# A change to a kernel

A Trainium2 kernel in raw Bass. Each change is traced through the code before it is run; then its result is given, and at the end why.

## The inputs

From the reference program:

~~~python
kernel_name = 'mk_macaron_d1_jaxref_r8_41ccc1'
~~~

The reference program's inputs, by name, type and shape:

~~~text
L0_attn_x: float32 [1, 2048, 128]
L0_attn_W_kv: float32 [128, 32]
L0_attn_g_kv: float32 [32]
L0_attn_W_kdec: float32 [32, 128]
L0_attn_W_vdec: float32 [32, 128]
L0_attn_W_q: float32 [128, 64]
L0_attn_W_qdec: float32 [64, 128]
L0_attn_W_krope: float32 [128, 512]
L0_attn_W_qrope: float32 [64, 512]
L0_attn_W_o: float32 [128, 128]
L0_ffn_Wqkv: float32 [6, 128, 3072]
L0_ffn_q_scale: float32 [6, 64]
L0_ffn_k_scale: float32 [6, 64]
L0_ffn_Wo: float32 [6, 1024, 128]
L0_ffn_ln_g: float32 [6, 128]
L0_ffn_ln_b: float32 [6, 128]
L0_ffn_W1: float32 [6, 128, 682]
L0_ffn_b1: float32 [6, 682]
L0_ffn_W2: float32 [6, 341, 128]
L0_ffn_b2: float32 [6, 128]
~~~

## The kernel

This version passes the check below. Parts that the changes do not touch are left out, as marked.

~~~python
from contextlib import ExitStack
import numpy as np
import concourse.bass as bass
from concourse import mybir
class NormBuffers:
    def __init__(self, M, V, src, xc, sq, ve, rs, dg):
        self.M, self.V, self.src, self.xc, self.sq, self.ve, self.rs, self.dg = M, V, src, xc, sq, ve, rs, dg
ALU = mybir.AluOpType
ACT = mybir.ActivationFunctionType
F32 = mybir.dt.float32
BF16 = mybir.dt.bfloat16
X = mybir.AxisListType.X
P = 128
T = 2048
TILES = T // P
DEPTH = 6
HEADS = 16
DH = 64
WIN = 32
HU = 4
# ... lines 21 to 26 stand in the diff
GT = T // G
NEG = -1.0e30
LN_EPS = 1e-5
QR, KR, CD, RD = 64, 32, 8, 32
QD = CD + RD
# ... lines 32 to 43 stand in the diff
    " wl_in wl_zero wl_slots lat_ready lat_sq lat_q lat_ms lat_mse lat_pow lat_diag lat_rs lat_spread lat_kv v_mm v_copied"
    " a_ready b_ready ra_ready rb_ready rope_ready"
    " q_roped sel_ready sc_ready row_max row_top row_neg row_exp ptl_ready ptl_even ptl_odd pv_part ol_copied ol_summed"
    " ol_rec ol_normed"
    " lo_tr lo_copied lo_mm lo_added"
)
def tables():
    f = np.float32
    half = np.arange(0, DH, 2, dtype=f)
    inv = (f(1.0) / (f(10000.0) ** (half / f(DH)))).astype(f)
    t = np.arange(T, dtype=f)
    fr = (t[:, None] * inv[None, :]).astype(f)
    fr = np.concatenate([fr, fr], -1)
    base = ((half + f(0.4 * DH)) / f(1.4 * DH)).astype(f)
    base = np.concatenate([base, base])
    local = (np.arange(T) % P - P // 2) / (WIN // 2)
# ... lines 60 to 77 stand in the diff
    e2 = np.concatenate([fr2, fr2], -1)
    ac, as_ = np.zeros((P, T)), np.zeros((P, T))
    sg2 = np.concatenate([-np.ones(RD // 2), np.ones(RD // 2)])
    for h in range(2):
        ac[64 * h:64 * h + RD] = np.cos(e2).T
        ac[64 * h + RD:64 * h + QD] = 1.0
        as_[64 * h:64 * h + RD] = (np.sin(e2) * sg2).T
    out = dict(ident=np.eye(P), wc=wc, ws=ws, carry=carry, wmask=wmask, causal=causal, ac=ac, as_=as_)
    return {k: np.ascontiguousarray(v, dtype=f) for k, v in out.items()}
def macaron_kernel(nc, i, c, out):
    with ExitStack() as ctx:
        def sb(name, shape, dt=F32):
            return ctx.enter_context(nc.sbuf_tensor(name, shape, dt))
        z = {n: ctx.enter_context(nc.semaphore(n)) for n in SEMAPHORES.split()}
        x_res = sb("x_res", [P, T])
        x_a = sb("x_a", [P, 1 + T + P])
# ... lines 94 to 100 stand in the diff
        ones_w = sb("ones_w", [P, P])
        neg_half = sb("neg_half", [P, 2 * HU])
        zeros = sb("zeros", [P, P])
        x_dram = i["L0_attn_x"].rearrange("a (n p) d -> p (a n) d", p=P)
        out_dram = out.rearrange("a (n p) d -> p (a n) d", p=P)
        load_input(nc, z, c, x_dram, x_res, x_a, x_b, ident, ident_h, wmask, causal, carry_f, mean_w, ones_w, neg_half, zeros)
        outer_norm(nc, z, "na", 0, x_res, x_a, ident, mean_w, ones_w, neg_half)
        window_stack(nc, z, i, c, 0, G, x_a, x_b, ident, ident_h, wmask, carry_f, mean_w, ones_w, neg_half, zeros)
        mix(nc, z, 0, x_res, x_a)
        n1 = G + DEPTH * G
        outer_norm(nc, z, "nb", n1, x_res, x_a, ident, mean_w, ones_w, neg_half)
        latent_attention(nc, z, i, c, x_res, x_a, x_b, ident, ident_h, causal, ones_w, neg_half, zeros)
        outer_norm(nc, z, "nc", n1 + G, x_res, x_a, ident, mean_w, ones_w, neg_half)
        window_stack(nc, z, i, c, 1, n1 + 2 * G, x_a, x_b, ident, ident_h, wmask, carry_f, mean_w, ones_w, neg_half, zeros)
        mix(nc, z, 1, x_res, x_a)
        store_output(nc, z, out_dram, x_res, ident)
# ... lines 117 to 123 stand in the diff
        @block.sync
        def _(sp):
            sp.dma_start(ident[:, :], c["ident"]).then_inc(z["const_in"], 16)
            for n in range(G):
                sp.dma_start(x_tok[:, 4 * n:4 * n + 4, :], x_dram[:, 4 * n:4 * n + 4, :]).then_inc(z["x_in"], 16)
            sp.dma_start(wmask_f[:, :, :], c["wmask"]).then_inc(z["const_in"], 16)
            sp.dma_start(causal_f[:, :], c["causal"]).then_inc(z["const_in"], 16)
            sp.dma_start(carry_f[:, :], c["carry"]).then_inc(z["const_in"], 16)
        @block.gpsimd
        def _(pool):
            nc.gpsimd.memset(mean_w[:, :], 1.0 / P).then_inc(z["consts_ready"], 1)
            nc.gpsimd.memset(neg_half[:, :], -0.5).then_inc(z["x_a_ready"], 1)
            nc.gpsimd.memset(ones_w[:, :], 1.0).then_inc(z["consts_ready"], 1)
            nc.gpsimd.memset(zeros[:, :], 0.0).then_inc(z["consts_ready"], 1)
            nc.gpsimd.memset(x_a[:, :], 0.0).then_inc(z["consts_ready"], 1)
            nc.gpsimd.memset(x_b[:, 0:1], 0.0).then_inc(z["consts_ready"], 1)
        @block.tensor
        def _(pe):
            pe.wait_ge(z["const_in"], 64)
            for n in range(G):
# ... lines 144 to 146 left out
                for m in range(4):
                    mm = pe.transpose(tp[:, n % 2, m * P:(m + 1) * P], x_tok[:, 4 * n + m, :], ident[:, :])
# ... lines 149 to 152 left out
            nc.vector.tensor_copy(ident_h[:, :], ident[:, :]).then_inc(z["consts_ready"], 1)
            nc.vector.tensor_copy(wmask[:, :, :], wmask_f[:, :, :]).then_inc(z["consts_ready"], 1)
            nc.vector.tensor_copy(causal[:, :], causal_f[:, :]).then_inc(z["consts_ready"], 1)
# ... lines 156 to 162 left out
def norm_var(nc, z, pe, b, mean_w, q, n):
# ... lines 164 to 166 left out
    for m in range(GT // P):
        mm = pe.matmul(b.V[:, m:m + 1], b.sq(n)[:, m * P:(m + 1) * P], mean_w[:, 0:1], start=True, stop=True)
# ... lines 169 to 199 left out
def outer_norm(nc, z, tag, q0, x_res, x_a, ident, mean_w, ones_w, neg_half):
    with ExitStack() as st:
# ... lines 202 to 204 left out
        ps = st.enter_context(nc.psum_tensor(f"{tag}_ps", [P, 2, GT], F32))
# ... lines 206 to 228 left out
        def _(dve):
            for n in range(G + 1):
                if n < G:
                    norm_centre(nc, z, dve, b, q0 + n, n)
                if n >= 1:
# ... lines 234 to 237 left out
                    nc.vector.tensor_tensor(x_a[:, 1 + m * GT:1 + (m + 1) * GT], b.xc(m), b.V, ALU.mult).then_inc(z["ln_scaled"], 1)
def window_stack(nc, z, i, c, k, q0, x_a, x_b, ident, ident_h, wmask, carry_f, mean_w, ones_w, neg_half, zeros):
    with ExitStack() as st:
        def sb(name, shape, dt=F32):
            return st.enter_context(nc.sbuf_tensor(f"{name}_{k}", shape, dt))
        w_qkv = sb("w_qkv", [P, 3, HEADS * DH])
# ... lines 244 to 248 left out
        qk_sw = sb("qk_sw", [P, 2, DH])
        wcos = sb("wcos", [P, TILES + 1, 2, DH])
        wsin = sb("wsin", [P, TILES + 1, 2, DH])
        tab_c = sb("tab_c", [P, 2, 2, DH])
        tab_s = sb("tab_s", [P, 2, 2, DH])
        xs = sb("xs", [P, 2, P])
        QK = 2 * HU * DH
# ... lines 256 to 263 stand in the diff
        qkt = sb("qkt", [P, 8, 4, KEYS])
# ... lines 265 to 275 stand in the diff
        fsmall = sb("fsmall", [P, 2, GT // P])
        fdg = sb("fdg", [P, GT // P, P])
        fsc = sb("fsc", [P, GT])
        hm = sb("hm", [P, 4, GT])
        ps = st.enter_context(nc.psum_tensor(f"ps_{k}", [P, 8, 512], F32))
        fb = NormBuffers(
            M=ps[:, 0, :], V=ps[:, 1, :], src=lambda n: f2["src"][:, n % 2, :],
# ... lines 283 to 291 stand in the diff
            with eng.Fori(1, TILES // 2) as pair:
                for s in range(8):
                    slot(s, pair, "steady")
            for s in range(8):
                slot(s, TILES // 2, "last")
        def clock(L, s, pair, part):
            def live(lag):
                return {"first": s >= lag, "steady": True, "last": s < lag}[part]
            def had(lag, back):
                return part != "first" or s - lag - back >= 0
            def done(lag, back=0):
                return (L + L0) * UNITS + pair * 8 + (s - lag - back + 1)
            return live, had, done
        def tile_no(L, s, pair):
            return (L + L0) * (TILES + 1) + pair * 2 + (s // UT + 1)
        def tiles_out(L, s, pair):
            return (L + L0) * TILES + pair * 2 + (s - LAG_Y - (UT - 1)) // UT + 1
        block = st.enter_context(nc.Block())
        @block.sync
        def _(sp):
            sp.dma_start(wcos[:, 0:TILES], c["wc"]).then_inc(z["const_in"], 16)
            sp.dma_start(wsin[:, 0:TILES], c["ws"]).then_inc(z["const_in"], 16)
            hf = DH // 2
            def attention_weights(L):
                sp.dma_start(w_qkv[:, :, :], i["L0_ffn_Wqkv"][bass.ds(L, 1)].rearrange("a p (t n) -> p (a t) n", t=3)).then_inc(z["wa_in"], 16)
                sp.dma_start(w_o[:, :, :], i["L0_ffn_Wo"][bass.ds(L, 1)].rearrange("a (c p) n -> p (a c) n", p=P)).then_inc(z["wa_in"], 16)
            def attention_scales(L):
                for q, name in enumerate(("L0_ffn_q_scale", "L0_ffn_k_scale")):
                    row = i[name][bass.ds(L, 1)]
                    sp.dma_start(qk_sc[:, q, :], row.to_broadcast([P, DH])).then_inc(z["wa_in"], 16)
                    sp.dma_start(qk_sw[:, q, 0:hf], row[:, hf:DH].to_broadcast([P, hf])).then_inc(z["wa_in"], 16)
                    sp.dma_start(qk_sw[:, q, hf:DH], row[:, 0:hf].to_broadcast([P, hf])).then_inc(z["wa_in"], 16)
            def feed_forward_weights(L):
                sp.dma_start(w_1[:, :], i["L0_ffn_W1"][bass.ds(L, 1)].rearrange("a p n -> p (a n)")).then_inc(z["wf_in"], 16)
                whole = 2 * P
                sp.dma_start(w_2[:, 0:2, :], i["L0_ffn_W2"][bass.ds(L, 1), 0:whole].rearrange("a (c p) n -> p (a c) n", p=P)).then_inc(z["wf_in"], 16)
                sp.dma_start(w_2[0:INNER - whole, 2, :], i["L0_ffn_W2"][bass.ds(L, 1), whole:INNER].rearrange("a p n -> p (a n)")).then_inc(z["wf_in"], 16)
                with nc.allow_non_contiguous_dma(reason="vectors onto partitions"):
                    for q, name in enumerate(("L0_ffn_ln_g", "L0_ffn_ln_b", "L0_ffn_b2")):
                        sp.dma_start(vec[:, q:q + 1], i[name][bass.ds(L, 1)].rearrange("a p -> p a")).then_inc(z["wf_in"], 16)
                    for q in range(2):
# ... lines 333 to 352 stand in the diff
            pool.wait_ge(z["const_in"], 64 + 32 * (k + 1))
            with pool.Fori(0, DEPTH) as L:
                def scaled_tables(tile, par):
                    flat = lambda t: t[:, bass.ds(tile, 1)].rearrange("p a q d -> p (a q) d")
                    nc.gpsimd.tensor_tensor(tab_c[:, par], flat(wcos), qk_sc[:, :, :], ALU.mult).then_inc(z["tab_ready"], 1)
                    nc.gpsimd.tensor_tensor(tab_s[:, par], flat(wsin), qk_sw[:, :, :], ALU.mult).then_inc(z["tab_ready"], 1)
                pool.wait_ge(z["wa_in"], (L + L0 + 1) * WA)
# ... lines 360 to 395 stand in the diff
        @block.tensor
        def _(pe):
            pe.wait_ge(z["consts_ready"], 8 + 4 * (k + 1))
            with pe.Fori(0, DEPTH) as L:
                pe.wait_ge(z["wa_in"], (L + L0 + 1) * WA)
                pe.wait_ge(z["x_a_ready"], (L + L0) * G + 1)
                def slot(s, pair, part):
                    live, had, done = clock(L, s, pair, part)
                    if live(0):
                        u = s % UT
# ... lines 406 to 423 stand in the diff
                            pe.wait_ge(z["exped"], done(LAG_S, 1))
                        else:
                            pe.wait_ge(z["exped"], (L + L0 + 1) * UNITS)
                        base = (s - LAG_Y - (UT - 1)) % 8
                        for m in range(2 * UT):
                            mm = pe.matmul(ps[:, 2, 384:512], w_o[:, m, :], ots[:, base + m // 2, m % 2, :],
                                           start=(m == 0), stop=(m == 2 * UT - 1))
                        mm.then_inc(z["y_ready"], 1)
                    if live(LAG_S):
                        n = (s - LAG_S) % 8
                        pe.wait_ge(z["tr_read"], done(LAG_S))
                        if had(LAG_S, 1):
                            pe.wait_ge(z["exped"], done(LAG_S, 1))
# ... lines 437 to 488 stand in the diff
                pe.wait_ge(z["wf_in"], (g + 1) * WF)
                pe.wait_ge(z["x_b_ready"], (g + 1) * TILES)
                q1 = q0 + L * G
                def mean(n):
                    pe.wait_ge(z["sh_lo"], g * G + (n + 1))
                    pe.wait_ge(z["sh_hi"], g * G + (n + 1))
                    norm_mean(nc, z, pe, fb, mean_w, q1 + n, n)
                def up(n, m):
                    j = 3 * n + m
                    lo, w = CH[m]
# ... lines 499 to 525 left out
                    if n + 1 < G:
                        norm_spread(nc, z, pe, fb, ones_w, q1 + n + 1, n + 1)
                    down(n, 2)
        @block.scalar
        def _(act):
# ... lines 531 to 584 stand in the diff
                def shift(n):
                    act.wait_ge(z["x_b_ready"], g * TILES + 4 * (n + 1))
                    if n >= 2:
                        act.wait_ge(z["ln_centred"], q1 + (n - 1))
                    nc.scalar.copy(f2["src"][0:64, n % 2, :], x_b[0:64, 1 + n * GT:1 + (n + 1) * GT]).then_inc(z["sh_lo"], 1)
                def gelu(n, m):
# ... lines 591 to 595 left out
                    nc.scalar.activation(f2["gl"][0:w, j % 2, :], ps[0:w, 4 + j % 2, :], ACT.Gelu,
                                         bias=vec[0:w, 6 + m:7 + m]).then_inc(z["gelu_ready"], 1)
# ... lines 598 to 607 left out
                    if n + 2 < G:
                        shift(n + 2)
        @block.vector
        def _(dve):
# ... lines 612 to 636 stand in the diff
                        if had(LAG_P, 2):
# ... lines 638 to 654 stand in the diff
                        if had(LAG_S, 2):
                            dve.wait_ge(z["negated"], done(LAG_S, 2))
                        m = mx[:, n % 2].rearrange("p (r b) -> p b r", b=2)
                        nc.vector.tensor_reduce(m, scores, X, ALU.max).then_inc(z["maxed"], 1)
                    if live(LAG_Y) and (s - LAG_Y) % UT == UT - 1:
                        dve.wait_ge(z["y_ready"], tiles_out(L, s, pair))
                        tile = pair * 2 + (s - LAG_Y - (UT - 1)) // UT
                        cols = bass.ds(tile * P + 1, P)
# ... lines 663 to 678 stand in the diff
                        shifted(pair * 2 + (s // UT + 1), (s // UT + 1) % 2)
                def shifted(tile, par):
                    nc.vector.tensor_copy(xs[0:64, par, :], x_a[0:64, bass.ds(tile * P + 1, P)]).then_inc(z["xs_ready"], 1)
                    nc.vector.tensor_copy(xs[64:P, par, :], x_a[64:P, bass.ds(tile * P, P)]).then_inc(z["xs_ready"], 1)
                dve.wait_ge(z["x_a_ready"], (L + L0) * G + 1)
# ... lines 684 to 688 left out
                def affine(n):
# ... lines 690 to 692 left out
                    nc.vector.scalar_tensor_tensor(fsc[:, :], fb.xc(n), vec[:, 0:1], fb.V, ALU.mult, ALU.mult).then_inc(z["ln_scaled"], 1)
# ... lines 694 to 741 left out
def store_output(nc, z, out_dram, x_res, ident):
    with ExitStack() as st:
        o_tok = st.enter_context(nc.sbuf_tensor("o_tok", [P, TILES, P], F32))
        tp = st.enter_context(nc.psum_tensor("turned_out", [P, 2, GT], F32))
        block = st.enter_context(nc.Block())
        @block.tensor
        def _(pe):
            for n in range(G):
                if n >= 2:
                    pe.wait_ge(z["out_ready"], n - 1)
                for m in range(4):
                    t = 4 * n + m
                    mm = pe.transpose(tp[:, n % 2, m * P:(m + 1) * P], x_res[:, t * P:(t + 1) * P], ident[:, :])
# ... lines 755 to 766 left out
def latent_attention(nc, z, i, c, x_res, x_a, x_b, ident, ident_h, causal, ones_w, neg_half, zeros):
    VW = CD + 1
    with ExitStack() as st:
        def sb(name, shape, dt=F32):
            return st.enter_context(nc.sbuf_tensor(name, shape, dt))
# ... lines 772 to 778 left out
        ws = {n: sb("ws_" + n, [t.shape[0], 2, 64]) for n, t in wa.items()}
# ... lines 780 to 793 left out
        RX = 8
# ... lines 795 to 806 left out
        ps = st.enter_context(nc.psum_tensor("ps_l", [P, 8, 512], F32))
        scale = 1.0 / float(np.sqrt(np.float32(QD)))
# ... lines 809 to 829 left out
        def _(sp):
# ... lines 831 to 839 left out
            hf = RD // 2
# ... lines 841 to 887 left out
        def _(pe):
            pe.wait_ge(z["wl_in"], WL)
            pe.wait_ge(z["wl_zero"], WZ - 2)
            for n in range(G):
# ... lines 892 to 901 left out
                for m in range(GT // P):
                    mm = pe.matmul(ps[:, 2, m:m + 1], lsq[:, m * P:(m + 1) * P], mean_kv[:, 0:1], start=True, stop=True)
# ... lines 904 to 906 left out
            for n in range(G):
# ... lines 908 to 910 left out
                for m in range(4):
                    t = 4 * n + m
                    mm = pe.matmul(ps[:, 4 + n % 2, m * P:(m + 1) * P], kvc[:, t * P:(t + 1) * P], wl_v[:, :], start=True, stop=True)
# ... lines 914 to 916 left out
            def rope(pair, j, half):
                w, n = items[j]
                first = isinstance(pair, int)
                cols = slice(1 + n * GT, 1 + (n + 1) * GT)
                flat = lambda t: t[:, :, :].rearrange("p h d -> p (h d)")
                if half == "a":
# ... lines 923 to 926 left out
                    if w == "q":
                        mm = pe.matmul(ps[:, 7, :], flat(ws["q"]), qc[:, n * GT:(n + 1) * GT], start=True, stop=True)
                    else:
                        pe.matmul(ps[:, 7, :], flat(ws["k"]), x_a[:, cols], start=True, stop=False)
                        mm = pe.matmul(ps[:, 7, :], flat(ws["kc"]), kvc[:, n * GT:(n + 1) * GT], start=False, stop=True)
                    mm.then_inc(z["a_ready"], 1)
                else:
                    pe.wait_ge(z["ra_ready"], pair * len(items) + (j + 1))
                    if w == "q":
                        mm = pe.matmul(ps[:, 7, :], flat(ws["qr"]), qc[:, n * GT:(n + 1) * GT], start=True, stop=True)
                    else:
                        mm = pe.matmul(ps[:, 7, :], flat(ws["kr"]), x_a[:, cols], start=True, stop=True)
                    mm.then_inc(z["b_ready"], 1)
            def scores(pair, b, y):
# ... lines 941 to 949 left out
                mm = pe.matmul(ps[:, y % 4, 0:w], qm[:, b, h, r * P:(r + 1) * P], kT[:, b, m * GT:m * GT + w],
                               start=True, stop=not end, skip_group_check=True)
                if end:
                    mm = pe.matmul(ps[:, y % 4, w - P:w], ident_h[:, :], causal[:, :], start=False, stop=True, skip_group_check=True)
                mm.then_inc(z["sc_ready"], 1)
            def turn(pair, y):
# ... lines 956 to 958 left out
                for t in range(width(y) // P):
                    mm = pe.transpose(ps[:, 4 + y % 2, t * P:(t + 1) * P], prow[:, y % RX, t * P:(t + 1) * P], ident[:, :])
                mm.then_inc(z["ptl_ready"], 1)
            def strips_sum(pair, x):
                w = 32 * min(4, rows[x][1] + 1)
                pe.wait_ge(z["ol_copied"], pair * len(rows) + (x + 1))
                pe.matmul(ps[:, 6, P + x * VW:P + (x + 1) * VW], osb[0:w, x % 2, :], sel[0:w, :], start=True, stop=True,
                          skip_group_check=True).then_inc(z["ol_summed"], 1)
            def out(pair, b, y):
# ... lines 968 to 974 left out
                for t in range(4 * m, min(4 * m + 4, r + 1)):
                    j = t % 4
                    mm = pe.matmul(ps[32 * j:32 * (j + 1), 6, 0:P], vp[:, b, h, t, :], ptl[:, y % 4, j * P:(j + 1) * P],
# ... lines 978 to 997 left out
            for n in range(G):
# ... lines 999 to 1001 left out
                for m in range(4):
                    mm = pe.transpose(ps[:, n % 2, m * P:(m + 1) * P], oall[:, 4 * n + m, :], ident[:, :])
# ... lines 1004 to 1164 left out
~~~

## The check

Each version is built for the chip and then run in the instruction-level simulator with its race detector on. The run must end, and the outputs must be finite and agree with the reference within bounds. A version can fail by a data race, a semaphore race, a deadlock, NaN or inf, wrong values, a read of memory that it has not written, or a refusal by the build. The simulator fills memory that was never written with NaN and refuses most reads of bytes that still belong to an earlier tile. The race detector takes semaphore waits and drains, with what follows from them, as order. Queue order serves between TensorE's matmuls and transposes, except in the row-tile case below; on another engine it does not order a compute instruction's write after an earlier compute instruction's read, whatever the distance. It also counts as data races, when nothing orders them, two engines on one PSUM bank and 32-partition quadrant, reads included; two matmuls from different row tiles of one tiling mode into one bank and quadrant; and two Pool instructions in which different Q7 cores both read or both write the same 16 partitions, the cores being counted from each operand's start partition. A wait on an engine's compute instruction covers its earlier compute instructions. Most reads of SBUF or PSUM bytes last written under another tensor's name are refused, padding included.

## Change 1, to the kernel above

~~~diff
--- before.py
+++ after.py
@@ -21,6 +21,8 @@
 UT = HEADS // HU
 UNITS = TILES * UT
 KEYS = P + WIN
+STRIP = 64
+SKEYS = STRIP + WIN
 INNER = 341
 CH = [(0, 128), (128, 128), (256, 85)]
 G = 4
@@ -32,12 +34,13 @@
 RMS_EPS = 1e-6
 PAIRS = HEADS // 2
 LAG_R, LAG_V, LAG_T, LAG_S, LAG_P, LAG_O, LAG_Y = 1, 1, 2, 3, 4, 5, 7
+VR = 8
 WA, WF = 16 * 8, 16 * 12
 SEMAPHORES = (
     "const_in consts_ready x_in wa_in wf_in"
-    " xs_ready tab_ready qk_ready squared summed clamped inv_ready normed t1_ready t2_ready rotated k_rotated"
-    " tr_ready tr_read s_ready k_carried maxed negated exped recip_ready weighted pt_ready pt_copied pt_read v_ready vs_ready v_read"
-    " o_ready v_carried ot_read y_ready x_b_ready"
+    " xs_ready tab_ready qk_ready squared summed clamped inv_ready t1_ready t2_ready rotated k_normed"
+    " tr_ready tr_read s_ready k_carried maxed negated exped recip_ready weighted pt_ready pt_read v_ready v_read v_strips"
+    " o_ready ot_read y_ready x_b_ready"
     " sh_lo sh_hi mean_ready ln_centred ln_squared var_ready vare_ready pow_ready ln_diag rstd_ready ln_scaled ln_ready"
     " up_ready gelu_ready prod_ready down_ready x_a_ready"
     " xt_ready x_res_ready mixed out_t_ready out_ready stored"
@@ -60,18 +63,18 @@
     grow = base[None, :].astype(np.float64) ** local[:, None]
     cos, sin = np.cos(fr), np.sin(fr)
     sgn = np.concatenate([-np.ones(DH // 2), np.ones(DH // 2)])
-    wc = np.stack([cos * grow, cos / grow], 1)
-    ws = np.stack([sin * sgn * grow, sin * sgn / grow], 1)
+    gain = float(DH) ** 0.5
+    wc = np.stack([gain * cos * grow, cos / grow], 1)
+    ws = np.stack([gain * sin * sgn * grow, sin * sgn / grow], 1)
     wc = wc.reshape(TILES, P, 2, DH).transpose(1, 0, 2, 3)
     ws = ws.reshape(TILES, P, 2, DH).transpose(1, 0, 2, 3)
     carry = (base.astype(np.float64) ** (P / (WIN // 2)))
     carry = np.concatenate([carry, carry])[:, None]
     i, j = np.arange(P)[:, None], np.arange(P)[None, :]
-    main = np.where((j <= i) & (j >= i - WIN), 0.0, NEG)
-    js = np.arange(WIN)[None, :]
-    side = np.where((i < WIN) & (js >= i), 0.0, NEG)
-    wmask = np.stack([np.concatenate([main, np.full((P, WIN), NEG)], 1),
-                      np.concatenate([main, side], 1)], 1)
+    at, js = np.arange(P)[:, None] % STRIP, np.arange(SKEYS)[None, :]
+    band = np.where((js >= at) & (js <= at + WIN), 0.0, NEG)
+    first = np.where((i < STRIP) & (js < WIN), NEG, band)
+    wmask = np.stack([first, band], 1)
     causal = np.where(j <= i, 0.0, NEG)
     inv2 = (1.0 / 10000.0 ** (np.arange(0, RD, 2, dtype=f) / RD)).astype(f)
     fr2 = np.outer(t, inv2).astype(f)
@@ -94,7 +97,7 @@
         x_b = sb("x_b", [P, 1 + T])
         ident = sb("ident", [P, P])
         ident_h = sb("ident_h", [P, P], BF16)
-        wmask = sb("wmask", [P, 2, KEYS], BF16)
+        wmask = sb("wmask", [P, 2, SKEYS], BF16)
         causal = sb("causal", [P, P], BF16)
         carry_f = sb("carry_f", [P, 1])
         mean_w = sb("mean_w", [P, P])
@@ -117,7 +120,7 @@
 def load_input(nc, z, c, x_dram, x_res, x_a, x_b, ident, ident_h, wmask, causal, carry_f, mean_w, ones_w, neg_half, zeros):
     with ExitStack() as st:
         x_tok = st.enter_context(nc.sbuf_tensor("x_tok", [P, TILES, P], F32))
-        wmask_f = st.enter_context(nc.sbuf_tensor("wmask_f", [P, 2, KEYS], F32))
+        wmask_f = st.enter_context(nc.sbuf_tensor("wmask_f", [P, 2, SKEYS], F32))
         causal_f = st.enter_context(nc.sbuf_tensor("causal_f", [P, P], F32))
         tp = st.enter_context(nc.psum_tensor("turned_in", [P, 2, GT], F32))
         block = st.enter_context(nc.Block())
@@ -256,8 +259,7 @@
         sq = sb("sq", [P, 2, QK])
         ss = sb("ss", [P, 2, 2 * HU])
         ssm = sb("ssm", [P, 2, 2 * HU])
-        inv = sb("inv", [P, 2, 2 * HU])
-        qn = sb("qn", [P, 2, QK])
+        inv = sb("inv", [P, 4, 2 * HU])
         t1 = sb("t1", [P, 2, QK])
         t2 = sb("t2", [P, 2, QK])
         rot = sb("rot", [P, 4, QK])
@@ -265,11 +267,10 @@
         mx = sb("mx", [P, 2, HU])
         nmx = sb("nmx", [P, 2, HU])
         sums = sb("sums", [P, 2, HU])
-        prob = sb("prob", [P, 2, HU, KEYS])
+        prob = sb("prob", [P, 2, HU, SKEYS])
         pt = sb("pt", [P, 2, HU, P])
-        pts = sb("pts", [P, 2, HU, WIN])
-        vt = sb("vt", [P, 8, HU, DH])
-        v_car = sb("v_car", [P, UT, HU, DH])
+        vt = sb("vt", [P, VR, HU, DH])
+        vs = sb("vs", [P, VR, 2, HU, DH])
         rec = sb("rec", [P, 2, HU])
         ots = sb("ots", [P, 8, 2, P])
         f2 = {n: sb("f" + n, [P, 2, GT]) for n in ("src", "xc", "sq", "xn", "gl")}
@@ -283,9 +284,8 @@
             xc=lambda n: f2["xc"][:, n % 2, :], sq=lambda n: f2["sq"][:, n % 2, :],
             ve=fsmall[:, 0, :], rs=fsmall[:, 1, :], dg=fdg)
         L0 = k * DEPTH
-        side = ps[:, 6, 256:256 + HU * WIN]
         heads_qk = lambda t: t.rearrange("p (q h d) -> p q h d", q=2, h=HU)
-        scores = ps[:, 2:4, 0:2 * KEYS].rearrange("p b (r j) -> p b r j", r=2)
+        scores = ps[:, 2:4, 0:2 * SKEYS].rearrange("p b (r j) -> p b r j", r=2)
         def slots(eng, slot):
             for s in range(8):
                 slot(s, 0, "first")
@@ -333,20 +333,30 @@
                         for m, (lo, w) in enumerate(CH):
                             b1 = i["L0_ffn_b1"][bass.ds(L, 1), q * INNER + lo:q * INNER + lo + w]
                             sp.dma_start(vec[0:w, 3 + 3 * q + m:4 + 3 * q + m], b1.rearrange("a p -> p a")).then_inc(z["wf_in"], 16)
+            def layer_values(L):
+                with sp.Fori(0, TILES // 2) as pair:
+                    for s in range(VR):
+                        sp.wait_ge(z["v_read"], (L + L0) * UNITS + pair * VR + (s + 1))
+                        sp.dma_start(vs[0:WIN, s, 0], vt[P - WIN:P, (s + UT) % VR]).then_inc(z["v_strips"], 16)
+                        sp.dma_start(vs[WIN:SKEYS, s, 0], vt[0:STRIP, s]).then_inc(z["v_strips"], 16)
+                        sp.dma_start(vs[0:SKEYS, s, 1], vt[WIN:P, s]).then_inc(z["v_strips"], 16)
             attention_weights(0)
             attention_scales(0)
             feed_forward_weights(0)
+            sp.wait_ge(z["consts_ready"], 8 + 4 * (k + 1))
             with sp.Fori(1, DEPTH) as L:
+                layer_values(L - 1)
                 sp.wait_ge(z["y_ready"], (L + L0) * TILES)
                 attention_weights(L)
                 sp.wait_ge(z["tab_ready"], (L + L0) * (2 * TILES + 2))
                 attention_scales(L)
                 sp.wait_ge(z["x_a_ready"], (L + L0) * G + 1)
                 feed_forward_weights(L)
+            layer_values(DEPTH - 1)
         @block.gpsimd
         def _(pool):
             nc.gpsimd.memset(qkt[:, :, :, :], 0.0).then_inc(z["consts_ready"], 1)
-            nc.gpsimd.memset(v_car[:, :, :, :], 0.0).then_inc(z["consts_ready"], 1)
+            nc.gpsimd.memset(vt[:, :, :, :], 0.0).then_inc(z["consts_ready"], 1)
             nc.gpsimd.memset(wcos[:, TILES], 0.0).then_inc(z["consts_ready"], 1)
             nc.gpsimd.memset(wsin[:, TILES], 0.0).then_inc(z["consts_ready"], 1)
             pool.wait_ge(z["consts_ready"], 8 + 4 * (k + 1))
@@ -360,36 +370,32 @@
                 scaled_tables(0, 0)
                 def slot(s, pair, part):
                     live, had, done = clock(L, s, pair, part)
-                    r2, par = s % 2, s // UT
+                    par = s // UT
+                    if live(0) and s % UT == 1:
+                        if had(0, 2):
+                            pool.wait_ge(z["t2_ready"], 2 * done(0, 2))
+                            pool.wait_ge(z["t1_ready"], done(0, 2))
+                        scaled_tables(pair * 2 + (par + 1), (par + 1) % 2)
+                    if live(LAG_S + 1):
+                        m = (s - LAG_S - 1) % 8
+                        pool.wait_ge(z["s_ready"], done(LAG_S + 1))
+                        nc.gpsimd.tensor_tensor(qkt[:, (m + UT) % 8, 2:4, 0:WIN], qkt[:, m, 2:4, P:KEYS],
+                                                carry_f[:, 0:1].unsqueeze(2).to_broadcast([P, 2, WIN]), ALU.mult).then_inc(z["k_carried"], 1)
                     if live(LAG_R):
                         n = (s - LAG_R) % 8
-                        pool.wait_ge(z["normed"], done(LAG_R))
-                        pool.wait_ge(z["tab_ready"], 2 * tile_no(L, s - LAG_R, pair))
-                        if had(LAG_R, 2):
-                            pool.wait_ge(z["rotated"], done(LAG_R, 2))
-                            pool.wait_ge(z["k_rotated"], done(LAG_R, 2))
-                        cb = tab_c[:, n // UT].unsqueeze(2).to_broadcast([P, 2, HU, DH])
-                        nc.gpsimd.tensor_tensor(heads_qk(t1[:, n % 2]), heads_qk(qn[:, n % 2]), cb, ALU.mult).then_inc(z["t1_ready"], 1)
                         pool.wait_ge(z["t1_ready"], done(LAG_R))
                         pool.wait_ge(z["t2_ready"], 2 * done(LAG_R))
                         if had(LAG_R, 4):
                             pool.wait_ge(z["tr_ready"], done(LAG_R, 4))
-                        nc.gpsimd.tensor_tensor(rot[:, n % 4, QK // 2:QK], t1[:, n % 2, QK // 2:QK], t2[:, n % 2, QK // 2:QK], ALU.add).then_inc(z["k_rotated"], 1)
-                    if live(0):
-                        if s % UT == 1:
-                            if had(0, 2):
-                                pool.wait_ge(z["t2_ready"], 2 * done(0, 2))
-                                pool.wait_ge(z["t1_ready"], done(0, 2))
-                            scaled_tables(pair * 2 + (par + 1), (par + 1) % 2)
-                        pool.wait_ge(z["clamped"], done(0))
-                        if had(0, 2):
-                            pool.wait_ge(z["normed"], done(0, 2))
-                        nc.gpsimd.tensor_tensor(inv[:, r2], ssm[:, r2], neg_half[:, 0:2 * HU], ALU.pow).then_inc(z["inv_ready"], 1)
-                    if live(LAG_S):
-                        m = (s - LAG_S) % 8
-                        pool.wait_ge(z["s_ready"], done(LAG_S))
-                        nc.gpsimd.tensor_tensor(qkt[:, (m + UT) % 8, 2:4, P:KEYS], qkt[:, m, 2:4, P - WIN:P],
-                                                carry_f[:, 0:1].unsqueeze(2).to_broadcast([P, 2, WIN]), ALU.mult).then_inc(z["k_carried"], 1)
+                        nc.gpsimd.tensor_tensor(rot[:, n % 4], t1[:, n % 2], t2[:, n % 2], ALU.add).then_inc(z["rotated"], 1)
+                        pool.wait_ge(z["clamped"], done(LAG_R))
+                        if had(LAG_R, 4):
+                            pool.wait_ge(z["exped"], done(LAG_R, 4))
+                        nc.gpsimd.tensor_tensor(inv[:, n % 4], ssm[:, n % 2], neg_half[:, 0:2 * HU], ALU.pow).then_inc(z["inv_ready"], 1)
+                        pool.wait_ge(z["rotated"], done(LAG_R))
+                        pool.wait_ge(z["inv_ready"], done(LAG_R))
+                        kh = rot[:, n % 4, QK // 2:QK].rearrange("p (h d) -> p h d", d=DH)
+                        nc.gpsimd.tensor_tensor(kh, kh, inv[:, n % 4, HU:2 * HU].unsqueeze(2).to_broadcast([P, HU, DH]), ALU.mult).then_inc(z["k_normed"], 1)
                 slots(pool, slot)
                 for n in range(G):
                     norm_rstd(nc, z, pool, fb, neg_half, q0 + L * G + n, n)
@@ -406,18 +412,9 @@
                         pe.wait_ge(z["xs_ready"], 2 * tile_no(L, s, pair))
                         if had(0, 2):
                             pe.wait_ge(z["squared"], done(0, 2))
-                            pe.wait_ge(z["normed"], done(0, 2))
+                            pe.wait_ge(z["t2_ready"], 2 * done(0, 2))
                         pe.matmul(ps[:, s % 2, :], xs[:, s // UT, :], w_qkv[:, 0:2, u * 256:(u + 1) * 256],
                                   start=True, stop=True).then_inc(z["qk_ready"], 1)
-                    if live(LAG_T):
-                        pe.wait_ge(z["rotated"], done(LAG_T))
-                        pe.wait_ge(z["k_rotated"], done(LAG_T))
-                        if had(LAG_T, 1):
-                            pe.wait_ge(z["tr_read"], done(LAG_T, 1))
-                        for m in range(4):
-                            mm = pe.transpose(ps[:, 4, m * P:(m + 1) * P],
-                                              rot[:, (s - LAG_T) % 4, m * P:(m + 1) * P], ident[:, :])
-                        mm.then_inc(z["tr_ready"], 1)
                     if live(LAG_Y) and (s - LAG_Y) % UT == UT - 1:
                         pe.wait_ge(z["ot_read"], done(LAG_Y))
                         if live(LAG_S):
@@ -437,52 +434,50 @@
                         if had(LAG_S, UT):
                             pe.wait_ge(z["k_carried"], done(LAG_S, UT))
                         first = part == "first" and n < UT
-                        m = wmask[:, 0 if first else 1].unsqueeze(1).to_broadcast([P, 2, KEYS])
+                        m = wmask[:, 0 if first else 1].unsqueeze(1).to_broadcast([P, 2, SKEYS])
                         for b in range(2):
                             pe.matmul(scores[:, b], ident_h[:, :], m, start=True, stop=False, skip_group_check=True)
                         for r in range(2):
-                            for b in range(2):
-                                h0 = 64 * b
-                                mm = pe.matmul(scores[:, b, r, :], qkt[h0:h0 + 64, n, r, 0:P], qkt[h0:h0 + 64, n, 2 + r, :],
-                                               start=False, stop=True, skip_group_check=True)
+                            for b, st in ((0, 0), (1, 1), (0, 1), (1, 0)):
+                                q0s, h0 = STRIP * st, 64 * b
+                                mm = pe.matmul(scores[q0s:q0s + STRIP, b, r, :], qkt[h0:h0 + 64, n, r, WIN + q0s:WIN + q0s + STRIP],
+                                               qkt[h0:h0 + 64, n, 2 + r, q0s:q0s + SKEYS], start=False, stop=True, skip_group_check=True)
                         mm.then_inc(z["s_ready"], 1)
                     if live(LAG_P):
                         n = (s - LAG_P) % 8
                         pe.wait_ge(z["weighted"], done(LAG_P))
-                        if part != "last" or s <= LAG_V:
-                            pe.wait_ge(z["v_read"], done(LAG_V, 1))
                         if had(LAG_P, 1):
                             pe.wait_ge(z["pt_read"], done(LAG_P, 1))
                         for h in range(HU):
-                            mm = pe.transpose(ps[:, 5, h * P:(h + 1) * P], prob[:, n % 2, h, 0:P], ident[:, :])
+                            mm = pe.transpose(ps[0:SKEYS, 5, h * P:(h + 1) * P], prob[:, n % 2, h, :], ident[:, :])
                         mm.then_inc(z["pt_ready"], 1)
-                        for h in range(HU):
-                            mm = pe.transpose(side[0:WIN, h * WIN:(h + 1) * WIN], prob[0:WIN, n % 2, h, P:KEYS], ident[0:WIN, 0:WIN])
-                        if not live(LAG_V):
-                            mm.then_inc(z["vs_ready"], 1)
+                    if live(LAG_T):
+                        pe.wait_ge(z["k_normed"], done(LAG_T))
+                        if had(LAG_T, 1):
+                            pe.wait_ge(z["tr_read"], done(LAG_T, 1))
+                        for m in range(4):
+                            mm = pe.transpose(ps[:, 4, m * P:(m + 1) * P],
+                                              rot[:, (s - LAG_T) % 4, m * P:(m + 1) * P], ident[:, :])
+                        mm.then_inc(z["tr_ready"], 1)
                     if live(LAG_V):
                         n = (s - LAG_V) % 8
-                        if had(LAG_V, 1) and not live(LAG_P):
+                        if had(LAG_V, 1):
                             pe.wait_ge(z["v_read"], done(LAG_V, 1))
-                        mm = pe.matmul(ps[:, 6, 0:256], xs[:, n // UT, :], w_qkv[:, 2, (n % UT) * 256:(n % UT + 1) * 256],
-                                       start=True, stop=True)
-                        mm.then_inc(z["v_ready"], 1)
+                        pe.matmul(ps[:, 6, 0:256], xs[:, n // UT, :], w_qkv[:, 2, (n % UT) * 256:(n % UT + 1) * 256],
+                                  start=True, stop=True).then_inc(z["v_ready"], 1)
                     if live(LAG_O):
                         n = (s - LAG_O) % 8
                         pe.wait_ge(z["pt_read"], done(LAG_O))
-                        pe.wait_ge(z["v_read"], done(LAG_O))
-                        if had(LAG_O, UT - 1):
-                            pe.wait_ge(z["v_carried"], done(LAG_O, UT - 1))
+                        pe.wait_ge(z["v_strips"], 48 * done(LAG_O))
                         if had(LAG_O, 1):
                             pe.wait_ge(z["ot_read"], done(LAG_O, 1))
-                        def head(h):
-                            return ps[64 * (h % 2):64 * (h % 2) + 64, 7, h // 2 * P:(h // 2 + 1) * P]
                         for r in range(HU // 2):
-                            for h in (2 * r, 2 * r + 1):
-                                pe.matmul(head(h), vt[:, n, h, :], pt[:, n % 2, h, :], start=True, stop=False, skip_group_check=True)
-                            for h in (2 * r, 2 * r + 1):
-                                mm = pe.matmul(head(h)[:, 0:WIN], v_car[P - WIN:P, n % UT, h, :], pts[P - WIN:P, n % 2, h, :],
-                                               start=False, stop=True, skip_group_check=True, tile_position=(P - WIN, 64 * (h % 2)))
+                            for st in range(2):
+                                for b in range(2):
+                                    h = 2 * r + b
+                                    mm = pe.matmul(ps[64 * b:64 * b + 64, 7, r * P + st * STRIP:r * P + (st + 1) * STRIP],
+                                                   vs[0:SKEYS, n, st, h, :], pt[0:SKEYS, n % 2, h, st * STRIP:(st + 1) * STRIP],
+                                                   start=True, stop=True, skip_group_check=True)
                         mm.then_inc(z["o_ready"], 1)
                 slots(pe, slot)
                 g = L + L0
@@ -531,54 +526,43 @@
             with act.Fori(0, DEPTH) as L:
                 def slot(s, pair, part):
                     live, had, done = clock(L, s, pair, part)
+                    if live(LAG_V + 1):
+                        n = (s - LAG_V - 1) % 8
+                        act.wait_ge(z["v_ready"], done(LAG_V + 1))
+                        if had(LAG_V + 1, UT):
+                            act.wait_ge(z["v_strips"], 48 * done(LAG_V + 1, UT))
+                        nc.scalar.copy(vt[:, n], ps[:, 6, 0:256].rearrange("p (h d) -> p h d", h=HU)).then_inc(z["v_read"], 1)
+                    if live(LAG_O + 1):
+                        n = (s - LAG_O - 1) % 8
+                        act.wait_ge(z["o_ready"], done(LAG_O + 1))
+                        nc.scalar.copy(ots[:, n].rearrange("p a t -> p (a t)"), ps[:, 7, 0:2 * P]).then_inc(z["ot_read"], 1)
                     if live(0):
                         act.wait_ge(z["qk_ready"], done(0))
                         if had(0, 2):
                             act.wait_ge(z["summed"], done(0, 2))
                         nc.scalar.activation(sq[:, s % 2], ps[:, s % 2, :], ACT.Square).then_inc(z["squared"], 1)
-                    if live(LAG_V + 1):
-                        n = (s - LAG_V - 1) % 8
-                        act.wait_ge(z["v_ready"], done(LAG_V + 1))
-                        if had(LAG_V + 1, 6):
-                            act.wait_ge(z["v_carried"], done(LAG_V + 1, 6))
-                        nc.scalar.copy(vt[:, n, :, 0:DH], ps[:, 6, 0:256].rearrange("p (h d) -> p h d", h=HU)).then_inc(z["v_read"], 1)
-                    if live(LAG_O + 1):
-                        n = (s - LAG_O - 1) % 8
-                        act.wait_ge(z["o_ready"], done(LAG_O + 1))
-                        nc.scalar.copy(ots[:, n].rearrange("p a t -> p (a t)"), ps[:, 7, 0:2 * P]).then_inc(z["ot_read"], 1)
-                    if live(LAG_O + 1):
-                        n = (s - LAG_O - 1) % 8
-                        act.wait_ge(z["o_ready"], done(LAG_O + 1))
-                        act.wait_ge(z["v_read"], done(LAG_O + 1))
-                        nc.scalar.copy(v_car[P - WIN:P, n % UT], vt[P - WIN:P, n]).then_inc(z["v_carried"], 1)
+                    if live(LAG_P):
+                        n = (s - LAG_P) % 8
+                        act.wait_ge(z["pt_ready"], done(LAG_P))
+                        if had(LAG_P, 2):
+                            act.wait_ge(z["o_ready"], done(LAG_P, 2))
+                        nc.scalar.copy(pt[0:SKEYS, n % 2].rearrange("p a t -> p (a t)"), ps[0:SKEYS, 5, :]).then_inc(z["pt_read"], 1)
+                    if live(LAG_S):
+                        n = (s - LAG_S) % 8
+                        act.wait_ge(z["negated"], done(LAG_S))
+                        if had(LAG_S, 2):
+                            act.wait_ge(z["pt_ready"], done(LAG_S, 2))
+                        for h in range(HU):
+                            e = nc.scalar.activation(prob[:, n % 2, h, :], scores[:, h % 2, h // 2, :], ACT.Exp, scale=inv[:, n % 4, h:h + 1],
+                                                     bias=nmx[:, n % 2, h:h + 1], accum_out=sums[:, n % 2, h:h + 1])
+                        e.then_inc(z["exped"], 1)
                     if live(LAG_T):
                         n = (s - LAG_T) % 8
                         act.wait_ge(z["tr_ready"], done(LAG_T))
                         if had(LAG_T, 6):
                             act.wait_ge(z["s_ready"], done(LAG_T, 6))
                             act.wait_ge(z["k_carried"], done(LAG_T, 6))
-                        nc.scalar.copy(qkt[:, n, :, 0:P], ps[:, 4, :].rearrange("p (a t) -> p a t", t=P)).then_inc(z["tr_read"], 1)
-                    if live(LAG_P):
-                        n = (s - LAG_P) % 8
-                        act.wait_ge(z["pt_ready"], done(LAG_P))
-                        if had(LAG_P, 2):
-                            act.wait_ge(z["o_ready"], done(LAG_P, 2))
-                        nc.scalar.copy(pt[:, n % 2].rearrange("p a t -> p (a t)"), ps[:, 5, :]).then_inc(z["pt_copied"], 1)
-                        if live(LAG_V):
-                            act.wait_ge(z["v_ready"], done(LAG_V))
-                        else:
-                            act.wait_ge(z["vs_ready"], (L + L0) * (LAG_P - LAG_V) + (s - LAG_V + 1))
-                        nc.scalar.copy(pts[P - WIN:P, n % 2].rearrange("p a t -> p (a t)"), side[0:WIN]).then_inc(z["pt_read"], 1)
-                    if live(LAG_S):
-                        n = (s - LAG_S) % 8
-                        act.wait_ge(z["negated"], done(LAG_S))
-                        if had(LAG_S, 2):
-                            act.wait_ge(z["pt_ready"], done(LAG_S, 2))
-                            act.wait_ge(z["pt_read"], done(LAG_S, 2))
-                        for h in range(HU):
-                            e = nc.scalar.activation(prob[:, n % 2, h, :], scores[:, h % 2, h // 2, :], ACT.Exp, scale=float(DH) ** 0.5,
-                                                     bias=nmx[:, n % 2, h:h + 1], accum_out=sums[:, n % 2, h:h + 1])
-                        e.then_inc(z["exped"], 1)
+                        nc.scalar.copy(qkt[:, n, :, WIN:KEYS], ps[:, 4, :].rearrange("p (a t) -> p a t", t=P)).then_inc(z["tr_read"], 1)
                 slots(act, slot)
                 g = L + L0
                 q1 = q0 + L * G
@@ -612,25 +596,6 @@
             with dve.Fori(0, DEPTH) as L:
                 def slot(s, pair, part):
                     live, had, done = clock(L, s, pair, part)
-                    if live(LAG_R):
-                        n = (s - LAG_R) % 8
-                        dve.wait_ge(z["inv_ready"], done(LAG_R))
-                        if had(LAG_R, 2):
-                            dve.wait_ge(z["t1_ready"], done(LAG_R, 2))
-                            dve.wait_ge(z["t2_ready"], 2 * done(LAG_R, 2))
-                        ib = inv[:, n % 2].unsqueeze(2).to_broadcast([P, 2 * HU, DH])
-                        nc.vector.tensor_tensor(qn[:, n % 2].rearrange("p (h d) -> p h d", d=DH),
-                                                ps[:, n % 2].rearrange("p (h d) -> p h d", d=DH), ib, ALU.mult).then_inc(z["normed"], 1)
-                        hf = DH // 2
-                        dve.wait_ge(z["normed"], done(LAG_R))
-                        dve.wait_ge(z["tab_ready"], 2 * tile_no(L, s - LAG_R, pair))
-                        if had(LAG_R, 2):
-                            dve.wait_ge(z["rotated"], done(LAG_R, 2))
-                            dve.wait_ge(z["k_rotated"], done(LAG_R, 2))
-                        a, b = heads_qk(t2[:, n % 2]), heads_qk(qn[:, n % 2])
-                        for lo, hi in ((0, hf), (hf, 0)):
-                            sn = tab_s[:, n // UT, :, lo:lo + hf].unsqueeze(2).to_broadcast([P, 2, HU, hf])
-                            nc.vector.tensor_tensor(a[:, :, :, lo:lo + hf], b[:, :, :, hi:hi + hf], sn, ALU.mult).then_inc(z["t2_ready"], 1)
                     if live(LAG_P):
                         n = (s - LAG_P) % 8
                         dve.wait_ge(z["exped"], done(LAG_P))
@@ -638,17 +603,17 @@
                             dve.wait_ge(z["weighted"], done(LAG_P, 2))
                         nc.vector.reciprocal(rec[:, n % 2], sums[:, n % 2]).then_inc(z["recip_ready"], 1)
                         dve.wait_ge(z["recip_ready"], done(LAG_P))
-                        nc.vector.tensor_tensor(prob[:, n % 2], prob[:, n % 2], rec[:, n % 2].unsqueeze(2).to_broadcast([P, HU, KEYS]),
+                        nc.vector.tensor_tensor(prob[:, n % 2], prob[:, n % 2], rec[:, n % 2].unsqueeze(2).to_broadcast([P, HU, SKEYS]),
                                                 ALU.mult).then_inc(z["weighted"], 1)
-                    if live(0):
-                        dve.wait_ge(z["squared"], done(0))
-                        if had(0, 2):
-                            dve.wait_ge(z["clamped"], done(0, 2))
-                        nc.vector.tensor_reduce(ss[:, s % 2], sq[:, s % 2].rearrange("p (h d) -> p h d", d=DH), X, ALU.add).then_inc(z["summed"], 1)
-                        dve.wait_ge(z["summed"], done(0))
-                        if had(0, 2):
-                            dve.wait_ge(z["inv_ready"], done(0, 2))
-                        nc.vector.tensor_scalar(ssm[:, s % 2], ss[:, s % 2], 1e-24, None, ALU.max).then_inc(z["clamped"], 1)
+                    hf = DH // 2
+                    if live(LAG_R):
+                        w = (s - LAG_R) % 8
+                        dve.wait_ge(z["squared"], done(LAG_R))
+                        dve.wait_ge(z["tab_ready"], 2 * tile_no(L, s - LAG_R, pair))
+                        if had(LAG_R, 2):
+                            dve.wait_ge(z["rotated"], done(LAG_R, 2))
+                        cb = tab_c[:, w // UT].unsqueeze(2).to_broadcast([P, 2, HU, DH])
+                        nc.vector.tensor_tensor(heads_qk(t1[:, w % 2]), heads_qk(ps[:, w % 2]), cb, ALU.mult).then_inc(z["t1_ready"], 1)
                     if live(LAG_S):
                         n = (s - LAG_S) % 8
                         dve.wait_ge(z["s_ready"], done(LAG_S))
@@ -663,16 +628,24 @@
                         nc.vector.tensor_tensor(x_b[:, cols], ps[:, 2, 384:512], x_a[:, cols], ALU.add).then_inc(z["x_b_ready"], 1)
                     if live(LAG_S):
                         dve.wait_ge(z["maxed"], done(LAG_S))
+                        dve.wait_ge(z["inv_ready"], done(LAG_S))
                         if had(LAG_S, 2):
                             dve.wait_ge(z["exped"], done(LAG_S, 2))
-                        nc.vector.tensor_scalar(nmx[:, n % 2], mx[:, n % 2], -float(DH) ** 0.5, None, ALU.mult).then_inc(z["negated"], 1)
+                        nc.vector.scalar_tensor_tensor(nmx[:, n % 2], mx[:, n % 2], -1.0, inv[:, n % 4, 0:HU], ALU.mult, ALU.mult).then_inc(z["negated"], 1)
                     if live(LAG_R):
-                        n = (s - LAG_R) % 8
-                        dve.wait_ge(z["t1_ready"], done(LAG_R))
-                        dve.wait_ge(z["t2_ready"], 2 * done(LAG_R))
-                        if had(LAG_R, 4):
-                            dve.wait_ge(z["tr_ready"], done(LAG_R, 4))
-                        nc.vector.tensor_tensor(rot[:, n % 4, 0:QK // 2], t1[:, n % 2, 0:QK // 2], t2[:, n % 2, 0:QK // 2], ALU.add).then_inc(z["rotated"], 1)
+                        a, b = heads_qk(t2[:, w % 2]), heads_qk(ps[:, w % 2])
+                        for lo, hi in ((0, hf), (hf, 0)):
+                            sn = tab_s[:, w // UT, :, lo:lo + hf].unsqueeze(2).to_broadcast([P, 2, HU, hf])
+                            nc.vector.tensor_tensor(a[:, :, :, lo:lo + hf], b[:, :, :, hi:hi + hf], sn, ALU.mult).then_inc(z["t2_ready"], 1)
+                    if live(0):
+                        dve.wait_ge(z["squared"], done(0))
+                        if had(0, 2):
+                            dve.wait_ge(z["clamped"], done(0, 2))
+                        nc.vector.tensor_reduce(ss[:, s % 2], sq[:, s % 2].rearrange("p (h d) -> p h d", d=DH), X, ALU.add).then_inc(z["summed"], 1)
+                        dve.wait_ge(z["summed"], done(0))
+                        if had(0, 2):
+                            dve.wait_ge(z["inv_ready"], done(0, 2))
+                        nc.vector.tensor_scalar(ssm[:, s % 2], ss[:, s % 2], 1e-24, None, ALU.max).then_inc(z["clamped"], 1)
                     if live(0) and s % UT == 1:
                         if had(0, 2):
                             dve.wait_ge(z["v_ready"], done(0, 2))
~~~

### Trace

1. Hunks in order.
 - Constants: `STRIP = 64`, `SKEYS = 96`, `VR = 8`. Semaphores `normed`, `k_rotated`, `pt_copied`, `vs_ready`, `v_carried` go; `k_normed` and `v_strips` come.
 - `tables`: gain 8 goes into the q tables; the mask becomes [128, 2, 96] per 64-query strip.
 - Buffers: `inv` gets four slots, `prob` narrows to 96, `vs` is new [P, 8, 2, 4, 64]; `qn`, `pts`, `v_car` go.
 - sync: `layer_values` issues three SBUF-to-SBUF DMAs per unit on `v_strips`.
 - Pool: carry, both rotary additions, `pow`, and k normalisation in place.
 - PE: strip scores (banks 2, 3), 96-row transposes (bank 5), transposes into bank 4 moved later, V (bank 6), output from `vs` (bank 7).
 - ACT: reordered; exp takes `inv` as scale; `pt` has 96 rows.
 - DVE: rotary products read PSUM banks 0 and 1; `nmx` multiplies by `inv`.

2. Mask and strips. Strip 0 keys are -32..63, strip 1 keys are 32..127. `qkt[..., q0s:q0s + SKEYS]` gives columns 0..95 and 64..159; with the 32 carried columns first, these are the same keys. `vs[0:WIN, s, 0]` takes vt rows 96..127 of the previous tile, `vs[WIN:SKEYS, s, 0]` rows 0..63, `vs[0:SKEYS, s, 1]` rows 32..127. Window `at <= js <= at + 32` is j in [i-32, i]. These agree.

3. Normalisation. Scores hold raw q (times 8) against normalised k, and the query sits on the partition, so `scale=inv[:, n % 4, h:h + 1]` is a legal [P, 1] operand and `nmx = -mx * inv` matches, as inv is positive. A masked -1e30 times inv becomes hugely negative, and its exp is 0. No value fault.

4. First reads. `vt` is memset. Unit 0 reads slot (0+4)%8 = 4, which is zeros in the first layer and old finite values later, under zero probability. sync waits `consts_ready` 8+4(k+1), with four memsets still counted. `qkt` is memset too. `vs` is written on rows 0..95 only, and the matmul reads `vs[0:SKEYS]`. `pt` and bank 5 use rows 0..95 on both sides. Closed.

5. PSUM. Is bank 0 or 1 read by ACT and DVE together? DVE waits `squared` of that unit before `t1`, and the next qk matmul waits `squared` and `2 * done(0, 2)` of `t2_ready`, which follows t1 on DVE. Score matmuls put row tile 64*b in bank 2+b only, so row tiles of one mode do not meet in a bank. Output matmuls contract 96 rows from partition 0, one row tile, with column tiles 0 and 64. The DVE read of y in bank 2 precedes `negated`, on which exp waits. Closed.

6. Deadlock, middle slot s. PE: qk(s) needs t2(s-2), from DVE slot s-1; scores(s-3) needs tr_read(s-3), from ACT slot s-1; transposes(s-2) need k_normed(s-2), from Pool slot s-1. ACT pt(s-4) needs PE slot s, which needs weighted(s-4), first on DVE, needing exped(s-4) from ACT slot s-1. DVE negated(s-3) needs inv_ready(s-3), Pool slot s-2. DVE summed(s) needs squared(s), issued earlier in ACT slot s. sync serves units in order, and 8 pairs of 8 make 64 = UNITS. In the last part the same lags drain. No cycle.

7. Reuse. `rot` and `inv` slots come back after four units: Pool waits `tr_ready` (which follows k_normed) and `exped` four back. `t1`, `t2` wait `rotated` two back. `sums` and `prob` are rewritten after `pt_ready` two back, which follows weighted and the reciprocal. `qkt` waits s_ready and k_carried of unit s-8. `vs` slot reuse: DMA of unit u+8 waits v_read(u+8); ACT first made an ots copy that waited o_ready(u+3), so the matmul of u is finished. All close on engine semaphores.

8. The DMA semaphore. Lines: `sp.wait_ge(z["v_read"], (L + L0) * UNITS + pair * VR + (s + 1))`, then three DMAs, each incrementing the single `v_strips` by 16. Readers: PE `pe.wait_ge(z["v_strips"], 48 * done(LAG_O))`, ACT `48 * done(LAG_V + 1, UT)`.
 First trips: unit 0's DMAs start after v_read 1. Unit 1's start after v_read 2, unit 2's after 3, unit 3's after 4. Does anything make sync wait for unit 0's landing before issuing unit 1's? sync itself has no wait on `v_strips`.
 Does v_read stall? ACT's copy of unit n waits `v_strips` only for unit n-4, under `had(LAG_V + 1, UT)`. So units 0 to 3 (12 DMAs, 192 increments) may be in flight together.
 PE at slot 5 waits for 48 before reading `vs[0:SKEYS, 0]`. By then ACT may have done vt copies of units 1, 2 and 3.

9. Can a different set of increments give 48? The Trainium skill's DMA page says a transfer runs on up to 16 engines that finish independently, that completion is not FIFO per issuing engine, and that two in-flight DMAs sharing a semaphore can satisfy the earlier one's wait through the later one's partial completions; it asks for one semaphore per in-flight slot. Example: unit 0's third DMA at 10 of 16, plus 6 early increments from unit 1, makes 32+10+6 = 48 with unit 0 not landed. HWDGE also posts 16-k at once when k is below 16.

10. Middle trip, unit 20: PE waits 48*21 = 1008 at slot 25, while v_read may have reached units 21 to 23, whose DMAs use the same counter. ACT's copy of unit 24 waits 1008 too, before overwriting slot 0, which unit 20's DMAs read. Both the PE read and the ACT overwrite lean on the ambiguous count. Only at a layer's end (48*64) is the total unambiguous.

11. Does another wait cover landing? PE's other waits there are `pt_read` and `ot_read`; neither chain follows unit 0's DMA. The other weight counters are waited at full totals (WA = 128, WF = 192), and PE waits all 64 of `const_in` though only ident is needed for the turn. The wait on `x_in` lies in left-out lines, so whether the passing code has a partial DMA wait is not shown.

12. Space: vs adds 16384 bytes per partition; qn 4096, v_car 4096, pts 1024 and prob 2048 go; net growth is near 5 KiB, and the total cannot be formed. No sign of refusal.

13. Forecast: values, banks and slot lags hold. The fault found is `v_strips`: up to four units' DMAs increment one counter while PE and ACT wait for intermediate multiples of 48, which other increments can meet. It is a semaphore race on the wait itself, first at unit 0's output matmul; the unordered `vs` read is its consequence. The remaining doubt is whether the detector takes the DMAs of one queue as ordered.

Verdict before the run: it fails with a semaphore race (chance of passing: 27 in 100).

### Result

The version failed with a semaphore race.

~~~text
SemaphoreRace: PE (I-990) waits for semaphore $129 v_strips >= 48, which can be met by SP (I-295) (incremented it to 16), SP (I-296) (incremented it to 32), SP (I-297) (incremented it to 48) and also by SP (I-313) (incremented it to 160), SP (I-314) (incremented it to 176), SP (I-315) (incremented it to 192): on hardware the wait may pass after either.
~~~

## Trying a fix

Steps 8 and 9 found this: PE's wait for 48 needs SP I-295 to I-297, unit 0's strips, yet I-313 to I-315, unit 3's, feed the same `v_strips`. Each slot gets its own counter; the ACT wait has the same slip and is mended too.

~~~diff
--- before.py
+++ after.py
@@ -40,5 +40,6 @@
     "const_in consts_ready x_in wa_in wf_in"
     " xs_ready tab_ready qk_ready squared summed clamped inv_ready t1_ready t2_ready rotated k_normed"
-    " tr_ready tr_read s_ready k_carried maxed negated exped recip_ready weighted pt_ready pt_read v_ready v_read v_strips"
+    " tr_ready tr_read s_ready k_carried maxed negated exped recip_ready weighted pt_ready pt_read v_ready v_read"
+    " v_strips_0 v_strips_1 v_strips_2 v_strips_3 v_strips_4 v_strips_5 v_strips_6 v_strips_7"
     " o_ready ot_read y_ready x_b_ready"
     " sh_lo sh_hi mean_ready ln_centred ln_squared var_ready vare_ready pow_ready ln_diag rstd_ready ln_scaled ln_ready"
@@ -305,4 +306,6 @@
         def tile_no(L, s, pair):
             return (L + L0) * (TILES + 1) + pair * 2 + (s // UT + 1)
+        def strips_in(L, s, pair):
+            return 48 * ((L + L0) * (TILES // 2) + pair + (s // VR + 1))
         def tiles_out(L, s, pair):
             return (L + L0) * TILES + pair * 2 + (s - LAG_Y - (UT - 1)) // UT + 1
@@ -338,7 +341,8 @@
                     for s in range(VR):
                         sp.wait_ge(z["v_read"], (L + L0) * UNITS + pair * VR + (s + 1))
-                        sp.dma_start(vs[0:WIN, s, 0], vt[P - WIN:P, (s + UT) % VR]).then_inc(z["v_strips"], 16)
-                        sp.dma_start(vs[WIN:SKEYS, s, 0], vt[0:STRIP, s]).then_inc(z["v_strips"], 16)
-                        sp.dma_start(vs[0:SKEYS, s, 1], vt[WIN:P, s]).then_inc(z["v_strips"], 16)
+                        landed = z[f"v_strips_{s}"]
+                        sp.dma_start(vs[0:WIN, s, 0], vt[P - WIN:P, (s + UT) % VR]).then_inc(landed, 16)
+                        sp.dma_start(vs[WIN:SKEYS, s, 0], vt[0:STRIP, s]).then_inc(landed, 16)
+                        sp.dma_start(vs[0:SKEYS, s, 1], vt[WIN:P, s]).then_inc(landed, 16)
             attention_weights(0)
             attention_scales(0)
@@ -469,5 +473,5 @@
                         n = (s - LAG_O) % 8
                         pe.wait_ge(z["pt_read"], done(LAG_O))
-                        pe.wait_ge(z["v_strips"], 48 * done(LAG_O))
+                        pe.wait_ge(z[f"v_strips_{n}"], strips_in(L, s - LAG_O, pair))
                         if had(LAG_O, 1):
                             pe.wait_ge(z["ot_read"], done(LAG_O, 1))
@@ -531,5 +535,5 @@
                         act.wait_ge(z["v_ready"], done(LAG_V + 1))
                         if had(LAG_V + 1, UT):
-                            act.wait_ge(z["v_strips"], 48 * done(LAG_V + 1, UT))
+                            act.wait_ge(z[f"v_strips_{(n + UT) % VR}"], strips_in(L, s - LAG_V - 1 - UT, pair))
                         nc.scalar.copy(vt[:, n], ps[:, 6, 0:256].rearrange("p (h d) -> p h d", h=HU)).then_inc(z["v_read"], 1)
                     if live(LAG_O + 1):
~~~

Each counter now receives 48 per use of its slot. Unit u+8's transfers follow v_read(u+8), which follows ACT's wait for unit u and, through o_ready(u+3), PE's wait for it, so no uncounted increment can meet either wait. The floor division gives the previous pair for units that wrap. The new risks are seven more semaphores, and a second fault hidden behind this one in the reordered engines. Chance of passing: 80 in 100.

The patched version passed the check.

The run confirms that a counter per `vs` slot satisfies the detector; the patched version was not run on a chip. It cures the fault: with eight counters, one unit at most is in flight on each. No wait is added, so up to four units still overlap; the cost is seven semaphores. ACT has no strip wait for a layer's last four units, so there PE's wait supplies the order. No run tested the ACT edit alone.

## Why change 1 failed

The rule is on the Trainium skill's DMA page: engines finish independently, in-flight DMAs sharing a semaphore can pass a wait early, and each in-flight slot needs its own. For a `wait_ge` like these, an uncounted increment is safe when ordered after the wait or after the increments that it counted. Before the change no DMA moved the values: PE read `vt` directly, and an ACT copy into `v_car`, signalled by `v_carried`, kept only the last 32 rows for the next tile. That page reports stale data on trn2, so a chip could read `vs` or overwrite `vt` early.

The trace in hindsight. Steps 8 and 9 decided it: one `v_strips`, four units and 192 increments possibly in flight, and an intermediate target. Recounted: 48 for unit 0, 48*21 = 1008 for unit 20, 32+10+6 = 48, and about 5 KiB net growth; all hold. Step 7's "All close on engine semaphores" is too wide for `vs`: `o_ready` shows that the old matmul is done, but that unit u's DMAs had landed before unit u+8's were issued rested on the same `v_strips` count. The run settles step 13's doubt: issue on SP's queue did not count as order between these increments. Step 10's ACT wait has the same fault; the message names only the PE wait, and the patched version changes both. Step 11 left `x_in` open because its wait is not printed; the patched version passes with it unchanged.

To carry over. When a change streams DMAs onto one semaphore and waits for intermediate totals, count how many can be in flight before the issuer is held; if another slot's increments can join the count, either order them after the wait or after the increments that it counts, or give each in-flight slot its own semaphore and wait for its full total.
